# A change to a kernel

A Trainium2 kernel in raw Bass. Each change is traced through the code before it is run; then its result is given, and at the end why.

## The inputs

From the reference program:

~~~python
kernel_name = 'mk_vit_tower_d1_tok_img1024_r4_5d6909'
~~~

The reference program's inputs, by name, type and shape:

~~~text
x: float32 [16, 3, 96, 96]
L0_tok_W: float32 [768, 256]
L0_tok_b: float32 [256]
L0_tok_class_token: float32 [1, 1, 256]
L0_tok_pos_emb: float32 [1, 37, 256]
L0_attn_w_qkv: float32 [256, 768]
L0_attn_w_o: float32 [256, 256]
L0_ffn_w_queries: float32 [256, 256]
L0_ffn_keys: float32 [4, 128, 2, 32]
L0_ffn_down_embed: float32 [4096, 256]
L0_ffn_up_embed: float32 [4096, 256]
L0_ffn_w_gate: float32 [512, 256]
L0_ffn_w_up: float32 [512, 256]
L0_ffn_w_down: float32 [256, 512]
~~~

## The kernel

This version passes the check below. Parts that the changes do not touch are left out, as marked.

~~~python
import concourse.bass as bass
from concourse import mybir
from contextlib import ExitStack
F32 = mybir.dt.float32
F16 = mybir.dt.float16
F32R = mybir.dt.float32r
BF16 = mybir.dt.bfloat16
U32 = mybir.dt.uint32
ALU = mybir.AluOpType
ACT = mybir.ActivationFunctionType
AX = mybir.AxisListType
B, CIN, IMG, PATCH = 16, 3, 96, 16
SIDE = IMG // PATCH
D = 256
S = SIDE * SIDE + 1
T = B * S
KC_TOK = CIN * PATCH * PATCH // 128
KC_OPEN = 3
DC = D // 128
H, DK = 16, 16
QR = 32
RT = 128 // QR
HR = H // RT
PER = 111 // S
GROUPS = [(b, min(PER, B - b)) for b in range(0, B, PER)]
# ... lines 26 to 28 left out
PAIRS = H // 2
FH, NK, FN, TOPK = 4, 128, 32, 8
SLOTS = FH * TOPK
E = 4096
EX = E // NK
INTER = 512
IC = INTER // 128
Q = 4
TT = 32
TILES = -(-T // 128)
TP = TILES * 128
BANK = 512
HALF = T // 2
ACT_HEADS = (1, 2)
POOL_HEADS = (3,)
# ... lines 44 to 50 stand in the diff
NEG = -1e30
C_ID = 0
C_COS = C_ID + 128
C_SIN = C_COS + S
C_CAUSAL = C_SIN + S
C_HEAD = C_CAUSAL + S
C_PAR = C_HEAD + HR
C_IOTA = C_PAR + 2 * DK
C_QUAD = C_IOTA + 128
C_ALL = C_QUAD + Q
def valid(j):
    return min(TT, (T - j * 128) // Q)
def vit_tower(nc, patches, w_tok, pos_rows, add_rows, w_qkv, w_o, wq_t, keys_pairs, down_t, up_e,
              gate_t, up_t, wdown_t, consts, out):
    ctx = ExitStack()
    with ctx:
        def sb(name, shape, dt=F32):
            return ctx.enter_context(nc.sbuf_tensor(name, shape, dt))
        def sem(name):
            return ctx.enter_context(nc.semaphore(name))
# ... lines 71 to 74 left out
        slot_a_words = RING * 2 * Q * EX * ROUND // 2
        w_words = DC * D + 2 * FH // 2 * NK + 2 * TP
        late = sb("late", [128, max(slot_a_words, w_words)])
        A = late[:, 0:slot_a_words].bitcast(F16).rearrange("p (i c a x t) -> p i c a x t", i=RING, c=ROUND // 2, a=2 * Q, x=EX)
# ... lines 79 to 88 left out
        rows = sb("rows", [128, TILES * D])
        hnT = rows[:, 0:DC * T].rearrange("p (k t) -> p k t", k=DC)
        resid = rows[:, :].rearrange("p (j d) -> p j d", j=TILES)
        actT = sb("actT", [128, IC, T])
# ... lines 93 to 100 left out
        sil = big[:, :].rearrange("p (e t) -> p e t", e=EX)
        at = 0
# ... lines 103 to 110 left out
        wtok = early[:, KC_TOK * T:tok_words].rearrange("p (k n) -> p k n", k=KC_TOK)
        kexp = early[:, 0:2 * B * HR * S].rearrange("p (a b h s) -> p a b h s", a=2, b=B, h=HR)
        slot_words = max(14 * D, RING * ROUND * 128 // 2)
        slots_base = nc.sbuf_base
        slots = sb("slots", [128, slot_words])
        slots_h = slots[:, :].bitcast(F16)
        R = slots_h[:, 0:RING * ROUND * 128].rearrange("p (i c y t) -> p i c y t", i=RING, c=ROUND // 2, y=128)
        up_raw = slots[:, 6 * D:10 * D].rearrange("p (k n) -> p k n", k=DC)
        gate_raw = slots[:, 10 * D:14 * D].rearrange("p (k n) -> p k n", k=DC)
        up_hi = nc.alloc_sbuf_tensor_at("up_hi", [128, DC, INTER], F32R, offset=slots_base + 4 * 2 * D)
        up_lo = nc.alloc_sbuf_tensor_at("up_lo", [128, DC, INTER], F32R, offset=slots_base + 4 * 10 * D)
        vT = slots[:, DC * T:3 * DC * T].rearrange("p (k b two s) -> p k b two s", k=DC, b=B, two=2)
        ue_flat = ue[:, :, :].rearrange("p e n -> p (e n)")
        qpad = ue_flat[:, 0:2 * PER * (FULL * ROWS + S)].rearrange("p (a x) -> p a x", a=2)
        vblk = ue_flat[:, 2 * PER * (FULL * ROWS + S):2 * PER * (FULL * ROWS + S) + B * D].rearrange("p (b c) -> p b c", b=B)
        xnT = actT[:, :, :].rearrange("p c t -> p (c t)")[:, 0:DC * T].rearrange("p (k t) -> p k t", k=DC)
        wqkv = part(DC * 3 * D).rearrange("p (k n) -> p k n", k=DC)
        q_left = part(2 * LEFT * S).rearrange("p (a s) -> p a s", a=2)
        wo = part(DC * D).rearrange("p (k n) -> p k n", k=DC)
        posful = part(D)
        addend = part(D)
        h = part(len(GROUPS) * D).rearrange("p (g n) -> p g n", n=D)
        pr = part(2 * H * S).rearrange("p (g h s) -> p g h s", g=2, h=H)
        pT = part(2 * PAIRS * ROWS).rearrange("p (g c r) -> p g c r", g=2, c=PAIRS)
        rot_at = at - 2 * H * S - 2 * PAIRS * ROWS
        rot = big[:, rot_at:rot_at + 4 * T].rearrange("p (i t) -> p i t", i=4)
        oT = part(2 * 2 * ROWS).rearrange("p (g a r) -> p g a r", g=2, a=2)
        xn = sb("xn", [128, 2, D])
        stats = sb("stats", [128, 6])
# ... lines 140 to 146 stand in the diff
        cand = sb("cand", [128, FH, TOPK, TOPK])
        best = sb("best", [128, TILES, FH, TOPK])
        besti = sb("besti", [128, FH, TOPK], U32)
        sel = sb("sel", [128, 2, FH, TOPK], U32)
        self_ = sb("self_", [128, 2, FH, TOPK])
        pick = sb("pick", [128, 2, FH, TOPK])
        oneh = sb("oneh", [128, FH, TOPK, TOPK])
        iota_rep = sb("iota_rep", [128, 128, 2], F16)
        over = sb("over", [128, FH, TOPK])
        ex = sb("ex", [128, TILES, FH, TOPK])
        den = sb("den", [128, TILES, FH])
        pack = sb("pack", [128, TILES, 4, SLOTS], F16)
        packT = sb("packT", [128, TILES, 4, TT], F16)
# ... lines 160 to 170 stand in the diff
        ld_con, ld_pos = sem("ld_con"), sem("ld_pos")
        ld_x = [sem(f"ld_x{k}") for k in range(KC_TOK)]
        ld_wtok = [sem(f"ld_wtok{k}") for k in range(KC_TOK)]
        ld_qkv, ld_wo, ld_nat, ld_ue = sem("ld_qkv"), sem("ld_wo"), sem("ld_nat"), sem("ld_ue")
        ld_de = [sem("ld_de0"), sem("ld_de1")]
        ld_res, st_h = sem("ld_res"), sem("st_h")
        st_out = [sem("st_out0"), sem("st_out1")]
        var_ready, rstd_ready = sem("var_ready"), sem("rstd_ready")
        dve_chain, pool_chain = sem("dve_chain"), sem("pool_chain")
        s_const, s_zero = sem("s_const"), sem("s_zero")
        ld_gate, ld_upw, ld_down = sem("ld_gate"), sem("ld_upw"), sem("ld_down")
        act_gated, gated_lo = sem("act_gated"), sem("gated_lo")
        pe_emb, xn_ready, pe_xn, xnT_ready = sem("pe_emb"), sem("xn_ready"), sem("pe_xn"), sem("xnT_ready")
# ... lines 184 to 190 stand in the diff
            sem("hn_ready"), sem("pe_hn"), sem("hnT_ready"), sem("hn_lo_ready"), sem("h_ready"))
        pe_q, qT_ready, pe_sim, sim_read = sem("pe_q"), sem("qT_ready"), sem("pe_sim"), sem("sim_read")
        pe_gate, pe_gu, gate_act, gu_done = (
            sem("pe_gate"), sem("pe_gu"), sem("gate_act"), sem("gu_done"))
        split_ready = sem("split_ready")
        pe_s, sil_ready = sem("pe_s"), sem("sil_ready")
        lg_ready, lg_exp, slots_ready = sem("lg_ready"), sem("lg_exp"), sem("slots_ready")
        pe_p, g_ready, pe_out, fin_ready = sem("pe_p"), sem("g_ready"), sem("pe_out"), sem("fin_ready")
        rounds = [(j, t0, min(ROUND, valid(j) - t0)) for j in range(TILES) for t0 in range(0, valid(j), ROUND)]
        NG = len(GROUPS)
# ... lines 201 to 207 left out
        def _(sp):
            for k in range(KC_TOK):
                sp.dma_start(patchT[:, k, :], patches[k * 128:(k + 1) * 128, :]).then_inc(ld_x[k], 16)
            sp.dma_start(posful[:, :], pos_rows).then_inc(ld_pos, 16)
            sp.dma_start(addend[:, :], add_rows).then_inc(ld_pos, 16)
            sp.dma_start(wqkv[:, :, :], w_qkv.rearrange("(k p) n -> p k n", p=128)).then_inc(ld_qkv, 16)
            sp.dma_start(wo[:, :, :], w_o.rearrange("(k p) n -> p k n", p=128)).then_inc(ld_wo, 16)
            sp.dma_start(wqT, wq_t.rearrange("(k p) n -> p k n", p=128)).then_inc(ld_nat, 16)
            sp.dma_start(keys2, keys_pairs.rearrange("a p n -> p a n")).then_inc(ld_nat, 16)
            for e2 in range(2):
                load_experts(sp, e2, e2)
            sp.dma_start(downT[:, :, :], wdown_t.rearrange("(c p) n -> p c n", p=128)).then_inc(ld_down, 16)
            sp.wait_ge(pe_v, B // 2)
            sp.dma_start(gate_raw, gate_t.rearrange("(k p) n -> p k n", p=128)).then_inc(ld_gate, 16)
            sp.dma_start(up_raw, up_t.rearrange("(k p) n -> p k n", p=128)).then_inc(ld_upw, 16)
            for gi, (b0, n) in enumerate(GROUPS):
                sp.wait_ge(h_ready, gi + 1)
                sp.dma_start(h_dram[b0 * S:(b0 + n) * S, :], h[0:n * S, gi, :]).then_inc(st_h, 16)
            up_v = up_e.rearrange("(e p) n -> p e n", p=128)
            w = EX // 4
            def load_up(c):
                sp.wait_ge(pe_wo, NG)
                sp.dma_start(ue[:, c * w:(c + 1) * w, :], up_v[:, c * w:(c + 1) * w, :]).then_inc(ld_ue, 16)
            for e2 in range(2, EX // 2):
                sp.wait_ge(split_ready, 2 * (e2 - 1))
                load_experts(sp, e2, e2 % 2)
                if e2 % 4 == 1:
                    load_up(e2 // 4 - 1)
# ... lines 236 to 241 stand in the diff
            for j in range(TILES):
                r = Q * valid(j)
                sp.wait_ge(fin_ready, j + 1)
                sp.dma_start(out[j * 128:j * 128 + r, :], fin[0:r, j % 2, :]).then_inc(st_out[j % 2], 16)
            for i in range(2):
                sp.wait_ge(st_out[i], 16 * len(range(i, TILES, 2)))
        @block.gpsimd
        def _(pool):
            nc.gpsimd.memset(nhalf[:, :], -0.5).then_inc(pool_chain, 1)
            nc.gpsimd.memset(qpad, 0.0).then_inc(s_zero, 1)
            nc.gpsimd.memset(qT[:, :, (TILES - 1) * 128:TP], 0.0).then_inc(s_zero, 1)
            def rstd(i, gi):
                r = GROUPS[gi][1] * S
                pool.wait_ge(var_ready, i + 1)
                nc.gpsimd.tensor_scalar(veps[0:r, i % 2, :], mv[0:r, i % 2, 1:2], EPS, None, ALU.add).then_inc(pool_chain, 1)
                pool.wait_ge(pool_chain, i + 2)
                nc.gpsimd.tensor_tensor(rs[0:r, i % 2, :], veps[0:r, i % 2, :], nhalf[0:r, :], ALU.pow).then_inc(rstd_ready, 1)
            for gi in range(NG):
                rstd(gi, gi)
            for a in range(2):
                pool.wait_ge(kT_ready, a + 1)
                for hh in POOL_HEADS:
# ... lines 264 to 272 stand in the diff
                    pool.wait_ge(pe_s, 2 * (i - SPLITS + 1))
                nc.gpsimd.tensor_copy(de_hi[:, i % SPLITS], de[:, i % 2]).then_inc(split_ready, 1)
                pool.wait_ge(split_ready, 2 * i + 1)
                nc.gpsimd.tensor_tensor(de_lo[:, i % SPLITS], de[:, i % 2], de_hi[:, i % SPLITS].bitcast(F32),
                                        ALU.subtract).then_inc(split_ready, 1)
        @block.scalar
        def _(act):
            for k in range(KC_TOK):
                act.dma_start(wtok[:, k, :], w_tok[k * 128:(k + 1) * 128, :]).then_inc(ld_wtok[k], 16)
# ... lines 282 to 285 left out
            nc.scalar.copy(iota_rep[:, :, :], con[:, C_IOTA:C_IOTA + 128].unsqueeze(2).broadcast_to([128, 128, 2])
                           ).then_inc(s_const, 1)
            def xn_copy(gi):
                b0, n = GROUPS[gi]
                act.wait_ge(pe_xn, gi + 1)
                r = n * S
                nc.scalar.copy(xnT[:, :, b0 * S:b0 * S + r],
                               ps[:, 6 + gi % 2, 0:2 * r].rearrange("p (k t) -> p k t", k=2)).then_inc(xnT_ready, 1)
            for gi in range(NG):
# ... lines 295 to 302 left out
            def spread(a):
                act.wait_ge(kT_ready, a + 1)
                for hh in ACT_HEADS:
                    nc.scalar.mul(kexp[:, a, :, hh, :], kT[:, a, :].rearrange("p (b s) -> p b s", s=S),
                                  con[:, C_HEAD + hh:C_HEAD + hh + 1]).then_inc(kexp_act, 1)
# ... lines 308 to 321 left out
            def exponentials(gi):
                r = GROUPS[gi][1] * S
                act.wait_ge(sc_sub, gi + 1)
                nc.scalar.activation(pr[0:r, gi % 2], pr[0:r, gi % 2], ACT.Exp,
                                     scale=DK ** -0.5).then_inc(exp_done, 1)
            def hn_copy(gi):
# ... lines 328 to 330 left out
                for dst in (hnT, hn_hi):
                    nc.scalar.copy(dst[:, :, b0 * S:b0 * S + r],
                                   ps[:, 6, 256:256 + 2 * r].rearrange("p (k t) -> p k t", k=2)).then_inc(hnT_ready, 1)
# ... lines 334 to 339 left out
            for gi, (b0, n) in enumerate(GROUPS):
# ... lines 341 to 344 left out
                nc.scalar.copy(pT[0:2 * S, gi % 2, :, 0:r].rearrange("p (a c) r -> p a c r", a=2),
                               ps[0:2 * S, 4:6, 0:4 * r].rearrange("p a (c r) -> p a c r", c=4)
                               ).then_inc(pT_ready, 1)
                if gi >= NG - 2:
                    gated_copy(2 * (gi - NG + 2))
# ... lines 350 to 352 left out
                nc.scalar.copy(oT[:, gi % 2, :, 0:r],
                               ps[:, 6, 0:256].rearrange("p (a r) -> p a r", a=2)[:, :, 0:r]).then_inc(oT_ready, 1)
                if gi >= NG - 2:
                    gated_copy(2 * (gi - NG + 2) + 1)
                if gi >= 2:
                    hn_copy(gi - 2)
                if gi + 2 < NG:
                    exponentials(gi + 2)
            hn_copy(NG - 2)
            hn_copy(NG - 1)
            act.wait_ge(s_zero, 2)
            for p in range(2):
                act.wait_ge(pe_q, p + 1)
                nc.scalar.copy(qT[:, p, 0:BANK], ps[:, 2 + 2 * p, :]).then_inc(qT_ready, 1)
                nc.scalar.copy(qT[:, p, BANK:TP].rearrange("p (q t) -> p q t", q=Q)[:, :, 0:valid(TILES - 1)],
                               ps[:, 3 + 2 * p, 0:T - BANK].rearrange("p (q t) -> p q t", q=Q)).then_inc(qT_ready, 1)
            e = 0
# ... lines 370 to 386 stand in the diff
            def chain(ins, then=dve_chain):
                counts[then] = counts.get(then, 0) + 1
                ins.then_inc(then, 1)
                newest[:] = [(then, counts[then])]
            def behind():
                dve.wait_ge(*newest[0])
            def moments(i, rows, src):
                behind()
                chain(nc.vector.bn_stats(stats[0:rows, :], src))
                behind()
                chain(nc.vector.bn_aggr(mv[0:rows, i % 2, :], stats[0:rows, :]), var_ready)
            def scaled(i, rows, src, dst, then):
                dve.wait_ge(rstd_ready, i + 1)
                behind()
                chain(nc.vector.tensor_scalar(dst, src, mv[0:rows, i % 2, 0:1], rs[0:rows, i % 2, :],
                                              ALU.subtract, ALU.mult), then)
            dve.wait_ge(ld_pos, 16 * 2)
            chain(nc.vector.tensor_tensor(posful[0:ROWS, :], posful[0:ROWS, :], addend[0:ROWS, :], ALU.add))
            def token_norm(gi):
                r = GROUPS[gi][1] * S
# ... lines 407 to 409 left out
            for gi, (b0, n) in enumerate(GROUPS):
                r = n * S
                dve.wait_ge(pe_emb, gi + 1)
                behind()
                chain(nc.vector.tensor_tensor(h[0:r, gi, :], ps[0:r, gi, 0:D], posful[0:r, :], ALU.add))
# ... lines 415 to 441 left out
            behind()
            for a in range(2):
                for hh in range(HR):
                    if hh in ACT_HEADS + POOL_HEADS:
                        continue
                    chain(nc.vector.tensor_scalar(kexp[:, a, :, hh, :], kT[:, a, :].rearrange("p (b s) -> p b s", s=S),
                                                  con[:, C_HEAD + hh:C_HEAD + hh + 1], None, ALU.mult), kexp_dve)
            par = con[0:2 * S, C_PAR:C_PAR + 2 * DK].unsqueeze(1).broadcast_to([2 * S, 2 * PAIRS, 2 * DK])
            def values(u):
                dve.wait_ge(pe_v, u + 1)
                chain(nc.vector.tensor_tensor(
                    vblk[0:2 * S, 2 * u:2 * u + 2, :].rearrange("p b (c d) -> p (b c) d", d=2 * DK),
                    ps[0:2 * S, 4 + u % 4, :].rearrange("p (c d) -> p c d", d=2 * DK), par, ALU.mult), v_dve)
            def softmax_front(gi):
                r = GROUPS[gi][1] * S
                dve.wait_ge(pe_sc, gi + 1)
                if gi >= 2:
                    dve.wait_ge(pe_pT, gi - 1)
                sc = ps[0:r, 0:RT, 0:HR * S].rearrange("p a (h s) -> p a h s", s=S)
                behind()
                chain(nc.vector.tensor_reduce(red[0:r, 0, :].rearrange("p (a h) -> p a h", a=RT), sc, AX.X, ALU.max))
                behind()
                chain(nc.vector.tensor_tensor(pr[0:r, gi % 2].rearrange("p (a h) s -> p a h s", a=RT), sc,
                                              red[0:r, 0, :].rearrange("p (a h) -> p a h", a=RT).unsqueeze(3)
                                              .broadcast_to([r, RT, HR, S]), ALU.subtract), sc_sub)
            def softmax_back(gi):
                r = GROUPS[gi][1] * S
                dve.wait_ge(exp_done, gi + 1)
# ... lines 470 to 480 stand in the diff
                behind()
                chain(nc.vector.tensor_tensor(h[0:r, gi, :], ps[0:r, 7, 0:D], h[0:r, gi, :], ALU.add), h_ready)
                moments(NG + gi, r, h[0:r, gi, :])
            def hidden_norm(gi):
                r = GROUPS[gi][1] * S
                if gi >= 2:
                    dve.wait_ge(pe_hn, gi - 1)
                scaled(NG + gi, r, h[0:r, gi, :], xn[0:r, gi % 2, :], hn_ready)
            def gated_rest(u):
                dve.wait_ge(act_gated, u + 1)
                raw, hi, lo = ((gate_raw, gate_hi, gate_lo), (up_raw, up_hi, up_lo))[u // 2]
                behind()
                chain(nc.vector.tensor_tensor(lo[:, u % 2, :], raw[:, u % 2, :], hi[:, u % 2, :].bitcast(F32),
                                              ALU.subtract), gated_lo)
# ... lines 495 to 501 left out
            for gi in range(1, NG):
# ... lines 503 to 505 left out
                if gi + 1 < NG:
# ... lines 507 to 511 left out
            hidden_norm(NG - 2)
            hidden(NG - 1)
            gated_rest(2)
            hidden_norm(NG - 1)
            gated_rest(3)
            for groups in (range(NG - 1), range(NG - 1, NG)):
                dve.wait_ge(hnT_ready, 2 * (groups.stop))
                cols = slice(groups.start * ROWS, min(T, groups.stop * ROWS))
                chain(nc.vector.tensor_tensor(hn_lo[:, :, cols], hnT[:, :, cols], hn_hi[:, :, cols].bitcast(F32),
                                              ALU.subtract), hn_lo_ready)
            iota8 = con[:, C_IOTA:C_IOTA + TOPK]
            def by_pairs(row):
                return row.rearrange("p (c t) -> p c t", t=2)
            def build_slots(i):
# ... lines 526 to 532 stand in the diff
                s_i = i % RING
                behind()
                chain(nc.vector.tensor_tensor(eqx[:, 0:c], iota_rep[:, 0:EX, :].unsqueeze(1).broadcast_to([128, c, EX, 2]),
                                              by_pairs(packT[:, j, 0, t0:t0 + w]).unsqueeze(2)
                                              .broadcast_to([128, c, EX, 2]), ALU.is_equal))
                chain(nc.vector.tensor_tensor(R[:, s_i, 0:c], iota_rep[:, :, :].unsqueeze(1).broadcast_to([128, c, 128, 2]),
                                              by_pairs(packT[:, j, 1, t0:t0 + w]).unsqueeze(2)
                                              .broadcast_to([128, c, 128, 2]), ALU.is_equal))
                behind()
                chain(nc.vector.tensor_tensor(
                    A[:, s_i, 0:c],
# ... lines 544 to 561 stand in the diff
                                              top[:, 0].unsqueeze(3).broadcast_to([128, FH, TOPK, TOPK]),
                                              top[:, 1].unsqueeze(2).broadcast_to([128, FH, TOPK, TOPK]), ALU.add))
                behind()
                cf = cand[:, :, :, :].rearrange("p h i j -> p h (i j)")
                for hh in range(FH):
                    chain(nc.vector.max(best[:, j, hh, :], cf[:, hh, :]))
# ... lines 568 to 578 stand in the diff
                chain(nc.vector.tensor_copy(self_[:, :, :, :], sel[:, :, :, :]))
                for p in range(2):
                    behind()
                    chain(nc.vector.tensor_tensor(oneh[:, :, :, :],
                                                  self_[:, p].unsqueeze(3).broadcast_to([128, FH, TOPK, TOPK]),
                                                  iota8.unsqueeze(1).unsqueeze(1).broadcast_to([128, FH, TOPK, TOPK]),
                                                  ALU.is_equal))
                    behind()
                    chain(nc.vector.tensor_tensor(oneh[:, :, :, :], oneh[:, :, :, :],
                                                  topf[:, p].unsqueeze(2).broadcast_to([128, FH, TOPK, TOPK]),
                                                  ALU.mult))
                    behind()
                    chain(nc.vector.tensor_reduce(pick[:, p], oneh[:, :, :, :], AX.X, ALU.add))
                behind()
                chain(nc.vector.tensor_scalar(over[:, :, :], pick[:, 0], float(EX), float(NK - 1), ALU.is_ge, ALU.mult))
                chain(nc.vector.tensor_scalar(pack[:, j, 0, :].rearrange("p (h k) -> p h k", h=FH), pick[:, 0],
                                              float(EX - 1), None, ALU.min))
# ... lines 596 to 631 stand in the diff
            n_p = 0
            def finish(j):
                v = valid(j)
                dve.wait_ge(pe_out, j + 1)
                if j == 0:
                    dve.wait_ge(ld_res, 16 * TILES)
                if j >= 2:
                    dve.wait_ge(st_out[j % 2], 16 * (j // 2))
                chain(nc.vector.scalar_tensor_tensor(fin[0:Q * v, j % 2, :], ps[0:Q * v, 4 + j % 2, 0:D],
                                                     1.0 / WSCALE, resid[0:Q * v, j, :], ALU.mult, ALU.add),
                      fin_ready)
            for i, (j, t0, w) in enumerate(rounds):
                dve.wait_ge(pe_p, i + 1)
                pv = flat(2 * (i % 2), Q * EX * w).rearrange("p (t q e) -> p q e t", e=EX, q=Q)
                dst = sil[:, :, j * 128:j * 128 + Q * valid(j)].rearrange("p e (q t) -> p q e t", q=Q)
                dst = dst[:, :, :, t0:t0 + w]
                behind()
                chain(nc.vector.tensor_tensor(dst, pv, dst, ALU.mult), g_ready)
                if i == RING - 1:
                    for ahead in range(RING, 2 * RING):
# ... lines 652 to 657 stand in the diff
        @block.tensor
        def _(pe):
            mm, tr = nc.tensor.matmul, nc.tensor.transpose
            def rows_T(gi, ready, bank, done, col=0):
                r = GROUPS[gi][1] * S
                pe.wait_ge(ready, gi + 1)
                for k in range(DC):
                    last = tr(ps[:, bank, col + k * r:col + (k + 1) * r], xn[0:r, gi % 2, k * 128:(k + 1) * 128],
                              ident[0:r, 0:r])
                last.then_inc(done, 1)
            def embed(gi, k):
                b0, n = GROUPS[gi]
                r = n * S
                return mm(ps[0:r, gi, 0:D], patchT[:, k, b0 * S:b0 * S + r], wtok[:, k, :],
# ... lines 672 to 676 left out
            for k in range(KC_OPEN):
                pe.wait_ge(ld_x[k], 16)
                pe.wait_ge(ld_wtok[k], 16)
                for gi in range(NG):
# ... lines 681 to 684 left out
            for gi in range(NG):
                for k in range(KC_OPEN, KC_TOK):
                    last = embed(gi, k)
                last.then_inc(pe_emb, 1)
# ... lines 689 to 691 left out
            def rope_input(t, a, odd):
                base = (D, 0)[t]
                for k in range(DC):
                    last = mm(ps[:, 4 * t + 2 * a + odd, 0:HALF], wqkv[:, k, base + odd:base + D:2],
# ... lines 696 to 703 left out
            pe.wait_ge(xn_ready, NG)
# ... lines 705 to 707 left out
            pe.wait_ge(xnT_ready, NG)
# ... lines 709 to 713 left out
            for c in range(DC):
                for a in range(2):
                    for k in range(DC):
                        last = mm(ps[:, 2 * c + a, 0:HALF], wqkv[:, k, 2 * D + c * 128:2 * D + (c + 1) * 128],
                                  xnT[:, k, a * HALF:(a + 1) * HALF], start=(k == 0), stop=(k == DC - 1))
                last.then_inc(pe_vT, 1)
            def values(u):
                for i in range(2):
                    b = 2 * u + i
                    for c in range(DC):
                        last = tr(ps[0:2 * S, 4 + u % 4, i * D + c * 128:i * D + (c + 1) * 128],
                                  vT[:, c, b, :, :].rearrange("p two s -> p (two s)"), ident)
                last.then_inc(pe_v, 1)
            def scores(gi):
                b0, n = GROUPS[gi]
                r = n * S
                if gi >= 1:
                    pe.wait_ge(sc_sub, gi)
# ... lines 732 to 734 left out
                for b in range(n):
                    w0 = (b * FULL + gi) * ROWS
                    for a in range(2):
                        for i in range(RT):
                            own = slice(QR * i, QR * (i + 1))
                            last = mm(ps[0:r, i, 0:HR * S],
# ... lines 741 to 743 left out
                last.then_inc(pe_sc, 1)
            def probs_T(gi):
                r = GROUPS[gi][1] * S
                pe.wait_ge(prob_ready, gi + 1)
                if gi >= 1:
                    pe.wait_ge(pT_ready, gi)
                for c in range(PAIRS):
                    last = tr(ps[0:2 * S, 4 + c // 4, (c % 4) * r:(c % 4 + 1) * r],
                              pr[0:r, gi % 2, 2 * c:2 * c + 2, :].rearrange("p h s -> p (h s)"), ident[0:r, 0:r])
                last.then_inc(pe_pT, 1)
            def attend(gi):
# ... lines 755 to 758 left out
                for i in range(n):
                    for c in range(PAIRS):
                        p0 = 32 * (c % 4)
                        col = 128 * (c // 4) + i * S
                        last = mm(ps[p0:p0 + 32, 6, col:col + S],
# ... lines 764 to 766 left out
                last.then_inc(pe_o, 1)
# ... lines 768 to 770 left out
            def project(gi):
# ... lines 772 to 775 left out
                for k in range(DC):
                    last = mm(ps[0:r, 7, 0:D], oT[:, gi % 2, k, 0:r], wo[:, k, :], start=(k == 0),
                              stop=(k == DC - 1))
                last.then_inc(pe_wo, 1)
# ... lines 780 to 801 left out
            for gi in range(NG):
# ... lines 803 to 805 left out
                if gi + 2 < NG:
# ... lines 807 to 809 left out
            hidden_T(NG - 2)
            hidden_T(NG - 1)
            pe.wait_ge(hnT_ready, 2 * NG)
            pe.wait_ge(ld_nat, 16 * 2)
            for p in range(2):
                for a in range(2):
                    for k in range(DC):
                        cols = (slice(0, BANK), slice(BANK, T))[a]
                        last = mm(ps[:, 2 + 2 * p + a, 0:cols.stop - cols.start], wqT[:, k, p * 128:(p + 1) * 128],
                                  hnT[:, k, cols],
# ... lines 820 to 831 stand in the diff
            def gated(bank, w, c, done):
                hi, lo = w
                for a in range(2):
                    parts = [(wt, src, k) for k in range(DC) for wt, src in ((hi, hn_hi), (hi, hn_lo), (lo, hn_hi))]
                    for n, (wt, src, k) in enumerate(parts):
                        last = mm(ps[:, bank + a, 0:HALF], wt[:, k, c * 128:(c + 1) * 128],
                                  src[:, k, a * HALF:(a + 1) * HALF], start=(n == 0), stop=(n == len(parts) - 1))
                last.then_inc(done, 1)
            pe.wait_ge(hn_lo_ready, 2)
# ... lines 841 to 852 stand in the diff
                        parts = [(half, src, k) for k in range(DC)
# ... lines 854 to 876 stand in the diff
                acc = ps[0:Q * v, 4 + j % 2, 0:D]
                if lo == 0:
                    if j == 0:
                        pe.wait_ge(sil_ready, EX)
                        pe.wait_ge(ld_ue, 16 * 4)
                        pe.wait_ge(ld_down, 16)
                    if j >= 2:
                        pe.wait_ge(fin_ready, j - 1)
                    for c in range(IC):
                        mm(acc, actT[:, c, j * 128:j * 128 + Q * v], downT[:, c, :], start=(c == 0), stop=False)
                    pe.wait_ge(g_ready, n_g)
                for e in range(lo, hi):
                    last = mm(acc, sil[:, e, j * 128:j * 128 + Q * v], ue[:, e, :], start=False, stop=(e == EX - 1))
                if hi == EX:
                    last.then_inc(pe_out, 1)
            for j in range(TILES):
                n_g, done = n_p, 0
                n_r = -(-valid(j) // ROUND)
                for i in range(n_r):
                    if j >= 1:
                        hi = EX * (i + 1) // n_r
                        experts(j - 1, done, hi, n_g)
# ... lines 899 to 906 stand in the diff
                        dense = flat(2 * (n_p % 2), 2 * BANK)[:, Q * EX * t:Q * EX * (t + 1)]
                        for a in range(2):
                            last = mm(dense, R[:, n_p % RING, t // 2, :, t % 2],
                                      A[:, n_p % RING, t // 2, Q * a:Q * (a + 1), :, t % 2]
                                      .rearrange("p q x -> p (q x)"),
                                      start=(a == 0), stop=(a == 1))
                    last.then_inc(pe_p, 1)
                    n_p += 1
            experts(TILES - 1, 0, EX, n_p)
def constants():
# ... lines 917 to 919 left out
    half = DK // 2
    freq = (1.0 / np.float32(10000.0) ** (np.arange(half, dtype=np.float32) / half)).astype(np.float32)
    ang = (np.arange(S, dtype=np.float32)[None, :] * freq[:, None]).astype(np.float32)
    pair = np.arange(128) % half
# ... lines 924 to 927 left out
    c[:, C_HEAD:C_HEAD + HR] = np.arange(HR)[None, :] == (np.arange(128) % QR // half)[:, None]
    c[:, C_PAR:C_PAR + 2 * DK] = (np.arange(2 * DK) // DK)[None, :] == (np.arange(128) // S)[:, None]
    c[:, C_IOTA:C_IOTA + 128] = np.arange(128)[None, :]
    c[:, C_QUAD:C_QUAD + Q] = np.arange(Q)[None, :] == (np.arange(128) // SLOTS)[:, None]
# ... lines 932 to 943 left out
    for hh in range(FH):
# ... lines 945 to 969 left out
~~~

## The check

Each version is built for the chip and then run in the instruction-level simulator with its race detector on. The run must end, and the outputs must be finite and agree with the reference within bounds. A version can fail by a data race, a semaphore race, a deadlock, NaN or inf, wrong values, a read of memory that it has not written, or a refusal by the build. The simulator fills memory that was never written with NaN and refuses most reads of bytes that still belong to an earlier tile. The race detector takes semaphore waits and drains, with what follows from them, as order. Queue order serves between TensorE's matmuls and transposes, except in the row-tile case below; on another engine it does not order a compute instruction's write after an earlier compute instruction's read, whatever the distance. It also counts as data races, when nothing orders them, two engines on one PSUM bank and 32-partition quadrant, reads included; two matmuls from different row tiles of one tiling mode into one bank and quadrant; and two Pool instructions in which different Q7 cores both read or both write the same 16 partitions, the cores being counted from each operand's start partition. A wait on an engine's compute instruction covers its earlier compute instructions. Most reads of SBUF or PSUM bytes last written under another tensor's name are refused, padding included.

## Change 1, to the kernel above

~~~diff
--- before.py
+++ after.py
@@ -44,7 +44,8 @@
 SEGS = [4, 4, 4, 4, 16]
 ROUND = 8
 RING = 4
-SIM_BANKS = (6, 0)
+GATED = 16
+EXP_AT = 25
 SPLITS = 4
 EPS = 1e-5
 WSCALE = float(2 ** 14)
@@ -140,7 +141,7 @@
         mv = sb("mv", [128, 2, 2])
         rs = sb("rs", [128, 2, 1])
         veps, nhalf = sb("veps", [128, 2, 1]), sb("nhalf", [128, 1])
-        red = sb("red", [128, 3, H])
+        red = sb("red", [128, 4, H])
         top = sb("top", [128, 2, FH, TOPK])
         topi = sb("topi", [128, 2, FH, TOPK], U32)
         topf = sb("topf", [128, 2, FH, TOPK])
@@ -160,11 +161,13 @@
         eqx = sb("eqx", [128, ROUND // 2, EX, 2], F16)
         wsel = sb("wsel", [128, TILES, TT // 2, 2, Q, 2], F16)
         fin = xn
-        sg = slots[:, 6 * D:6 * D + T]
+        sg = (slots[:, 6 * D:6 * D + T], rows[:, 0:T])
         kT = slots[:, 0:DC * T].rearrange("p (a t) -> p a t", a=DC)
         ps = ctx.enter_context(nc.psum_tensor("ps", [128, 8, 512], F32))
         def flat(bank, width):
             return ps[:, bank:bank + 2, :].rearrange("p a c -> p (a c)")[:, 0:width]
+        def dense_bank(e):
+            return 2 + 2 * (e % 2) if e < GATED else (2, 4, 0)[(e - GATED) % 3]
         def halves(tile):
             return tile.rearrange("p (a t) -> p a t", a=2)
         h_dram = nc.dram_tensor("h_scratch", (T, D), F32, kind="Internal").ap()
@@ -184,7 +187,8 @@
         kexp_pool, q_ready, pe_qk, rope_done, kT_ready, kexp_dve, kexp_act = (
             sem("kexp_pool"), sem("q_ready"), sem("pe_qk"), sem("rope_done"), sem("kT_ready"), sem("kexp_dve"), sem("kexp_act"))
         pe_vT, vT_ready, pe_v, v_dve, v_act = sem("pe_vT"), sem("vT_ready"), sem("pe_v"), sem("v_dve"), sem("v_act")
-        pe_sc, sc_sub, exp_done, prob_ready = sem("pe_sc"), sem("sc_sub"), sem("exp_done"), sem("prob_ready")
+        pe_sc, sc_sub, exp_done, prob_ready, rden_ready = (
+            sem("pe_sc"), sem("sc_sub"), sem("exp_done"), sem("prob_ready"), sem("rden_ready"))
         pe_pT, pT_ready, pe_o, oT_ready, pe_wo = (
             sem("pe_pT"), sem("pT_ready"), sem("pe_o"), sem("oT_ready"), sem("pe_wo"))
         hn_ready, pe_hn, hnT_ready, hn_lo_ready, h_ready = (
@@ -236,6 +240,7 @@
             load_up(3)
             sp.wait_ge(st_h, 16 * NG)
             sp.wait_ge(pe_s, EX)
+            sp.wait_ge(gu_done, IC)
             for j in range(TILES):
                 r = Q * valid(j)
                 sp.dma_start(resid[0:r, j, :], h_dram[j * 128:j * 128 + r, :]).then_inc(ld_res, 16)
@@ -264,9 +269,18 @@
                     head = con[:, C_HEAD + hh:C_HEAD + hh + 1].unsqueeze(2).broadcast_to([128, B, S])
                     nc.gpsimd.tensor_tensor(kexp[:, a, :, hh, :], kT[:, a, :].rearrange("p (b s) -> p b s", s=S),
                                             head, ALU.mult).then_inc(kexp_pool, 1)
+            def probabilities(gi):
+                r = GROUPS[gi][1] * S
+                pool.wait_ge(rden_ready, gi + 1)
+                nc.gpsimd.tensor_tensor(pr[0:r, gi % 2], pr[0:r, gi % 2],
+                                        red[0:r, 2 + gi % 2, :].unsqueeze(2).broadcast_to([r, H, S]),
+                                        ALU.mult).then_inc(prob_ready, 1)
             for i in range(EX // 2):
                 if i == 2:
+                    probabilities(0)
                     for gi in range(NG):
+                        if gi + 1 < NG:
+                            probabilities(gi + 1)
                         rstd(NG + gi, gi)
                 pool.wait_ge(ld_de[i % 2], 16 * (i // 2 + 1))
                 if i >= SPLITS:
@@ -370,17 +384,19 @@
             act.wait_ge(st_h, 16 * NG)
             for j, seg in enumerate(SEGS):
                 for i in range(seg):
-                    if j == TILES - 1 and i == 5:
+                    if e == EXP_AT:
                         act.wait_ge(lg_ready, 1)
-                        nc.scalar.activation(ex[:, :, :, :], ex[:, :, :, :], ACT.Exp).then_inc(lg_exp, 1)
+                        nc.scalar.activation(ex[:, 0:IC], ex[:, 0:IC], ACT.Exp).then_inc(lg_exp, 1)
                     act.wait_ge(pe_s, e + 1)
-                    nc.scalar.activation(halves(sil[:, e, :]), ps[:, 2 + 2 * (e % 2):4 + 2 * (e % 2), 0:HALF], ACT.Silu).then_inc(sil_ready, 1)
+                    nc.scalar.activation(halves(sil[:, e, :]), ps[:, dense_bank(e):dense_bank(e) + 2, 0:HALF], ACT.Silu).then_inc(sil_ready, 1)
                     e += 1
                 if j < IC:
                     act.wait_ge(pe_gate, j + 1)
-                    if j >= 1:
-                        act.wait_ge(gu_done, j)
-                    nc.scalar.activation(halves(sg), ps[:, 2:4, 0:HALF], ACT.Silu).then_inc(gate_act, 1)
+                    if j >= 2:
+                        act.wait_ge(gu_done, j - 1)
+                    nc.scalar.activation(halves(sg[j % 2]), ps[:, 2:4, 0:HALF], ACT.Silu).then_inc(gate_act, 1)
+            act.wait_ge(lg_ready, 2)
+            nc.scalar.activation(ex[:, IC:TILES], ex[:, IC:TILES], ACT.Exp).then_inc(lg_exp, 1)
         @block.vector
         def _(dve):
             counts, newest = {}, []
@@ -470,11 +486,9 @@
                 behind()
                 chain(nc.vector.tensor_reduce(red[0:r, 1, :], pr[0:r, gi % 2], AX.X, ALU.add))
                 behind()
-                chain(nc.vector.reciprocal(red[0:r, 2, :], red[0:r, 1, :]))
-                behind()
-                chain(nc.vector.tensor_tensor(pr[0:r, gi % 2], pr[0:r, gi % 2],
-                                              red[0:r, 2, :].unsqueeze(2).broadcast_to([r, H, S]), ALU.mult),
-                      prob_ready)
+                if gi >= 2:
+                    dve.wait_ge(prob_ready, gi - 1)
+                chain(nc.vector.reciprocal(red[0:r, 2 + gi % 2, :], red[0:r, 1, :]), rden_ready)
             def hidden(gi):
                 r = GROUPS[gi][1] * S
                 dve.wait_ge(pe_wo, gi + 1)
@@ -526,7 +540,7 @@
                 j, t0, w = rounds[i]
                 c = w // 2
                 if i == 0:
-                    dve.wait_ge(pe_sim, TILES)
+                    dve.wait_ge(pe_sim, IC + 1)
                     dve.wait_ge(pe_gu, IC)
                 if i >= RING:
                     dve.wait_ge(pe_p, i - RING + 1)
@@ -544,18 +558,17 @@
                     eqx[:, 0:c].unsqueeze(2).broadcast_to([128, c, 2 * Q, EX, 2]),
                     wsel[:, j, t0 // 2:t0 // 2 + c].rearrange("p c a q t -> p c (a q) t").unsqueeze(3)
                     .broadcast_to([128, c, 2 * Q, EX, 2]), ALU.mult), slots_ready)
-            for j in range(TILES):
-                for p in range(2):
-                    dve.wait_ge(pe_sim, j + 1)
-                    at = SIM_BANKS[j % 2]
-                    simv = ps[:, at:at + 2, p * 2 * NK:(p + 1) * 2 * NK].rearrange("p a (h k) -> p a h k", h=2)
-                    behind()
-                    for hh in range(FH):
-                        chain(nc.vector.max(top[:, p, hh, :], simv[:, hh // 2, hh % 2]))
-                    behind()
-                    for hh in range(FH):
-                        chain(nc.vector.max_index(topi[:, p, hh, :], top[:, p, hh, :], simv[:, hh // 2, hh % 2]),
-                              sim_read if hh == FH - 1 else dve_chain)
+            def best_keys(j, p):
+                dve.wait_ge(pe_sim, j + 1)
+                simv = ps[:, 6:8, p * 2 * NK:(p + 1) * 2 * NK].rearrange("p a (h k) -> p a h k", h=2)
+                behind()
+                for hh in range(FH):
+                    chain(nc.vector.max(top[:, p, hh, :], simv[:, hh // 2, hh % 2]))
+                behind()
+                for hh in range(FH):
+                    chain(nc.vector.max_index(topi[:, p, hh, :], top[:, p, hh, :], simv[:, hh // 2, hh % 2]),
+                          sim_read if hh == FH - 1 else dve_chain)
+            def best_pairs(j):
                 behind()
                 chain(nc.vector.tensor_copy(topf[:, :, :, :], topi[:, :, :, :]))
                 chain(nc.vector.tensor_tensor(cand[:, :, :, :],
@@ -568,11 +581,8 @@
                 behind()
                 for hh in range(FH):
                     chain(nc.vector.max_index(besti[:, hh, :], best[:, j, hh, :], cf[:, hh, :]))
-                behind()
-                if j == TILES - 1:
-                    chain(nc.vector.tensor_tensor(ex[:, :, :, :], best[:, :, :, :],
-                                                  best[:, :, :, 0:1].broadcast_to([128, TILES, FH, TOPK]),
-                                                  ALU.subtract), lg_ready)
+            def places(j):
+                behind()
                 chain(nc.vector.tensor_scalar(sel[:, 0], besti[:, :, :], 3, None, ALU.logical_shift_right))
                 chain(nc.vector.tensor_scalar(sel[:, 1], besti[:, :, :], TOPK - 1, None, ALU.bitwise_and))
                 behind()
@@ -596,36 +606,52 @@
                 behind()
                 chain(nc.vector.tensor_tensor(pack[:, j, 1, :].rearrange("p (h k) -> p h k", h=FH), pick[:, 1],
                                               over[:, :, :], ALU.max))
-                if j < IC:
-                    dve.wait_ge(gate_act, j + 1)
-                    dve.wait_ge(pe_gu, j + 1)
-                    chain(nc.vector.scalar_tensor_tensor(halves(actT[:, j, :]), halves(sg), WSCALE,
-                                                         ps[:, 4:6, 0:HALF], ALU.mult, ALU.mult), gu_done)
-            dve.wait_ge(lg_exp, 1)
-            exf = ex[:, :, :, :].rearrange("p j h k -> p (j h) k")
-            denf = den[:, :, :].rearrange("p j h -> p (j h)")
-            chain(nc.vector.tensor_reduce(denf, exf, AX.X, ALU.add))
-            behind()
-            chain(nc.vector.reciprocal(denf, denf))
-            behind()
-            chain(nc.vector.scalar_tensor_tensor(exf, exf, WSCALE,
-                                                 denf.unsqueeze(2).broadcast_to([128, TILES * FH, TOPK]),
-                                                 ALU.mult, ALU.mult))
-            behind()
-            wj = ex[:, :, :, :].rearrange("p j h k -> p j (h k)")
-            chain(nc.vector.tensor_copy(pack[:, :, 2, :], wj))
-            behind()
-            chain(nc.vector.tensor_tensor(pack[:, :, 3, :], wj, pack[:, :, 2, :], ALU.subtract))
-            behind()
-            chain(nc.vector.transpose(packT[:, :, :, :].rearrange("p j a t -> p (j a t)"),
-                                      pack[:, :, :, :].rearrange("p j a s -> p (j a s)")))
-            behind()
+            def gated_product(j):
+                dve.wait_ge(gate_act, j + 1)
+                dve.wait_ge(pe_gu, j + 1)
+                chain(nc.vector.scalar_tensor_tensor(halves(actT[:, j, :]), halves(sg[j % 2]), WSCALE,
+                                                     ps[:, 0:2, 0:HALF], ALU.mult, ALU.mult), gu_done)
+            def logits(lo, hi):
+                behind()
+                chain(nc.vector.tensor_tensor(ex[:, lo:hi], best[:, lo:hi],
+                                              best[:, lo:hi, :, 0:1].broadcast_to([128, hi - lo, FH, TOPK]),
+                                              ALU.subtract), lg_ready)
             own = con[:, C_QUAD:C_QUAD + Q].unsqueeze(1).unsqueeze(3).broadcast_to([128, TT // 2, Q, 2])
-            for j in range(TILES):
-                for a in range(2):
-                    chain(nc.vector.tensor_tensor(wsel[:, j, :, a], own,
-                                                  by_pairs(packT[:, j, 2 + a, :]).unsqueeze(2)
-                                                  .broadcast_to([128, TT // 2, Q, 2]), ALU.mult))
+            def weights(lo, hi, n_exp):
+                dve.wait_ge(lg_exp, n_exp)
+                exf = ex[:, lo:hi].rearrange("p j h k -> p (j h) k")
+                denf = den[:, lo:hi].rearrange("p j h -> p (j h)")
+                behind()
+                chain(nc.vector.tensor_reduce(denf, exf, AX.X, ALU.add))
+                behind()
+                chain(nc.vector.reciprocal(denf, denf))
+                behind()
+                chain(nc.vector.scalar_tensor_tensor(exf, exf, WSCALE,
+                                                     denf.unsqueeze(2).broadcast_to([128, (hi - lo) * FH, TOPK]),
+                                                     ALU.mult, ALU.mult))
+                behind()
+                wj = ex[:, lo:hi].rearrange("p j h k -> p j (h k)")
+                chain(nc.vector.tensor_copy(pack[:, lo:hi, 2, :], wj))
+                behind()
+                chain(nc.vector.tensor_tensor(pack[:, lo:hi, 3, :], wj, pack[:, lo:hi, 2, :], ALU.subtract))
+                behind()
+                chain(nc.vector.transpose(packT[:, lo:hi].rearrange("p j a t -> p (j a t)"),
+                                          pack[:, lo:hi].rearrange("p j a s -> p (j a s)")))
+                behind()
+                for j in range(lo, hi):
+                    for a in range(2):
+                        chain(nc.vector.tensor_tensor(wsel[:, j, :, a], own,
+                                                      by_pairs(packT[:, j, 2 + a, :]).unsqueeze(2)
+                                                      .broadcast_to([128, TT // 2, Q, 2]), ALU.mult))
+            for j in range(IC):
+                best_keys(j, 0)
+                best_keys(j, 1)
+                best_pairs(j)
+                if j == IC - 1:
+                    logits(0, IC)
+                places(j)
+                gated_product(j)
+            weights(0, IC, 1)
             for i in range(RING):
                 build_slots(i)
             dve.wait_ge(sil_ready, EX)
@@ -652,6 +678,17 @@
                         build_slots(ahead)
                 elif RING <= i < len(rounds) - RING:
                     build_slots(i + RING)
+                if i == 4:
+                    best_keys(IC, 0)
+                elif i == 5:
+                    best_keys(IC, 1)
+                elif i == 7:
+                    best_pairs(IC)
+                    logits(IC, TILES)
+                elif i == 9:
+                    places(IC)
+                elif i == 10:
+                    weights(IC, TILES, 2)
                 if t0 + w == valid(j) and j >= 1:
                     finish(j - 1)
             finish(TILES - 1)
@@ -820,12 +857,12 @@
                                   start=(k == 0), stop=(k == DC - 1))
                 last.then_inc(pe_q, 1)
             def sims(j):
-                if j >= 2:
-                    pe.wait_ge(sim_read, 2 * (j - 1))
+                if j >= 1:
+                    pe.wait_ge(sim_read, 2 * j)
                 for p in range(2):
                     for i in range(2):
                         own = slice(2 * FN * i, 2 * FN * (i + 1))
-                        last = mm(ps[:, SIM_BANKS[j % 2] + i, p * 2 * NK:(p + 1) * 2 * NK],
+                        last = mm(ps[:, 6 + i, p * 2 * NK:(p + 1) * 2 * NK],
                                   qT[own, p, j * 128:(j + 1) * 128], keys2[own, p, :], start=True, stop=True)
                 last.then_inc(pe_sim, 1)
             pe.wait_ge(qT_ready, 2)
@@ -841,12 +878,14 @@
             e = 0
             for j, seg in enumerate(SEGS):
                 for i in range(seg):
-                    if j >= 1 and i < 2:
-                        pe.wait_ge((gate_act, gu_done)[i], j)
+                    if j >= 1 and i == 0:
+                        pe.wait_ge(gate_act, j)
+                    if e == GATED + 2:
+                        pe.wait_ge(gu_done, IC)
                     if e % 2 == 0:
                         pe.wait_ge(split_ready, 2 * (e // 2 + 1))
                     if e >= 2:
-                        pe.wait_ge(sil_ready, e - 1)
+                        pe.wait_ge(sil_ready, e - 1 if e < GATED + 3 else e - 2)
                     if e == 1:
                         pe.wait_ge(qT_ready, 4)
                     for a in range(2):
@@ -854,23 +893,22 @@
                                  for half, src in ((de_hi, hn_hi), (de_hi, hn_lo), (de_lo, hn_hi))]
                         own = slice(128 * (e % 2), 128 * (e % 2) + 128)
                         for n, (half, src, k) in enumerate(parts):
-                            last = mm(ps[:, 2 + 2 * (e % 2) + a, 0:HALF], half[:, (e // 2) % SPLITS, k, own],
+                            last = mm(ps[:, dense_bank(e) + a, 0:HALF], half[:, (e // 2) % SPLITS, k, own],
                                       src[:, k, a * HALF:(a + 1) * HALF], start=(n == 0), stop=(n == len(parts) - 1))
                     last.then_inc(pe_s, 1)
                     if e == 1:
                         sims(0)
-                    if e == 3:
-                        sims(1)
                     e += 1
                 if j < IC:
                     pe.wait_ge(sil_ready, e - 1)
                     if j == 0:
                         pe.wait_ge(gated_lo, 2 * DC)
                     gated(2, (gate_hi, gate_lo), j, pe_gate)
-                    pe.wait_ge(sil_ready, e)
-                    gated(4, (up_hi, up_lo), j, pe_gu)
-                if j + 2 < TILES:
-                    sims(j + 2)
+                    if j >= 1:
+                        pe.wait_ge(gu_done, j)
+                    gated(0, (up_hi, up_lo), j, pe_gu)
+                if j + 1 < TILES:
+                    sims(j + 1)
             n_p = 0
             def experts(j, lo, hi, n_g):
                 v = valid(j)
@@ -899,8 +937,8 @@
                         done = hi
                     w = min(ROUND, valid(j) - i * ROUND)
                     pe.wait_ge(slots_ready, n_p + 1)
-                    if n_p == 1:
-                        pe.wait_ge(sil_ready, EX - 1)
+                    if n_p < 2:
+                        pe.wait_ge(sil_ready, EX - 1 + n_p)
                     if n_p >= 2:
                         pe.wait_ge(g_ready, n_p - 1)
                     for t in range(w):
~~~

### Trace

1. Diff in order.
- Constants: `SIM_BANKS` goes; `GATED = 16` and `EXP_AT = 25` come. `red` has 4 rows.
- `sg` becomes two buffers: slots words 1536..2127 and rows words 0..591. `dense_bank(e)` picks the PSUM pair. New semaphore `rden_ready`.
- SP: the resid loads also wait `gu_done` IC.
- Pool: `probabilities(gi)` scales `pr` and increments `prob_ready`.
- Act: exp of `ex` is split 0:4 and 4:5; silu reads `dense_bank(e)`; the gate wait moves to `gu_done, j - 1`.
- DVE: the reciprocal goes to `red[.., 2 + gi % 2]`; tile work is cut into functions; tile 4 moves into the round loop.
- PE: sims always use banks 6,7; the up product uses 0,1; dense experts rotate over three pairs; start waits change.

2. Sizes: S=37, T=592, TILES=5, NG=6, IC=4, EX=32, `valid(4)`=20. Rounds are 4·4+3=19. `red` grows by 64 bytes per partition, and the total cannot be formed here.

3. Pool softmax. Is the exponent data ready? DVE waits `exp_done`, reduces `pr`, passes `behind()`, then issues the reciprocal with `rden_ready`. Pool's `pool.wait_ge(rden_ready, gi + 1)` therefore follows both Act's write and DVE's read of `pr`. For gi=2 the reciprocal rewrites red row 2 after `prob_ready` 1, which is Pool's read for gi=0; gi=5 waits 4, which covers gi=3. The next DVE write of `pr[gi%2]` waits `pe_pT`, and PE transposes only after `prob_ready`. Operands are fp32 in SBUF, all starting at partition 0, so each Q7 core keeps its own 16 partitions. PSUM is not touched.

4. Can Pool's order lock up? It is prob0, prob1, rstd6, prob2, rstd7, prob3, rstd8, prob4, rstd9, prob5, rstd10, rstd11. prob(k) needs `rstd(NG+k-2)` done first, hence hidden(k-2), hence project(k-2). Act at trip gi calls `hn_copy(gi - 2)`, needing rstd(NG+gi-2), which lies behind prob(gi-1); that exponential is older. The main attention loops of DVE (lines 503-511) and PE (803-809) are left out. The printed tail, `hidden_norm(NG - 2)` then `hidden(NG - 1)`, shows hidden 4 done inside the loop. That fits a two-group lag, and no printed line closes a cycle. Pool's splits i=0,1 come first; their loads are issued by SP before `pe_v`, with the body of `load_experts` left out. Those splits already had to finish before rstd6.

5. `sg[1]` overlaps `hnT` (rows 0..1183). Readers of hnT are the q matmuls and the hn_lo subtract. Act waited `pe_q` 2; PE waits `hn_lo_ready` 2 before the gated and dense products, and Act's gate j=1 waits `pe_gate` 2. Both readers are finished. The resid loads overwrite rows only after `gu_done` 4. For j=2, Act waits `gu_done` 1, the product that read sg[0]; for j=3 it waits 2, which covers sg[1].

6. `sg[0]` against R slot 3 (words 1536..2047): R is written after gated_product(3), `weights` with its `behind()`, and more waits. The sg[0] read is complete. Its former use as up_raw ended before `gated_lo` 4, which PE awaits before the first gate. Both views carry the name slots.

7. Banks in the gated phase. Gate in 2,3 at end of segment j: last expert there is e-2, and `sil_ready, e - 1` covers it. Expert 4j on bank 2 waits `gate_act` j. Expert 4j+1 on bank 4 waits sil_ready 4j, covering expert 4j-1. The removed `gu_done` wait at i=1 guarded the up product in bank 4, which is now elsewhere. Up in 0,1 waits `gu_done` j from j=1. For j=0 the last readers of banks 0,1 were softmax subtractions, which precede the hnT_ready PE awaited.

8. Banks from e=16: 2,4,0,2,4,0... e=16 waits gate_act 4. e=17 waits sil_ready 16, covering e=15. e=18 on bank 0 waits `gu_done` 4. e=19 waits sil_ready 17, covering e=16 on bank 2. e=31 on bank 2 waits 29, covering e=28. Is the threshold one trip off? `GATED + 3` is 19, the first trip with a same-phase predecessor three back, and e=18 still waits 17. It holds.

9. Hand-over to rounds. Round 0 uses banks 0,1, last dense expert e=30: wait 31. Round 1 uses 2,3, last e=31: wait 32. The tile 0 accumulator in bank 4 waits sil_ready 32. The fifth sims stay in 6,7 during the rounds, while rounds and accumulators use 0..5, so DVE's late reads meet no other engine.

10. Sims. sims(0) after e=1; sims(j) for j=1..4 after segment j-1, waiting `sim_read` 2j, i.e. both key halves of tile j-1. DVE reads tile j after `pe_sim` j+1. Row tile 0 writes only bank 6 and row tile 64 only bank 7. For deadlock: sims(4) needs best_keys(3), which follows gated_product(2), which needs pe_gu 3; all come earlier in PE order. PE's up j waits `gu_done` j, needing sims(j-1), already issued.

11. Act at e=25 waits `lg_ready` 1. logits(0,4) needs sims(3), issued after segment 2; no cycle. DVE's weights(0,4) waits `lg_exp` 1, while PE at e≥18 needs only `gu_done` 4, already given by DVE. build_slots(0) waits `pe_sim` 5, so qT and keys under A are finished.

12. Tile 4 in the rounds. Keys at i=4 and 5, pairs and logits at 7, places at 9, weights at 10. Its first slots are round 16, built at i=12. weights at 10 waits `lg_exp` 2; Act, past its loop, waits `lg_ready` 2 from i=7. Rounds 4..7 are built at i=3, and 8..18 at i=4..14, so none is missed. Round 15 belongs to tile 3.

13. DVE same-engine hazards. Is queue order being relied on? `best_keys`, `best_pairs`, `logits`, `places` and the reduce in `weights` each open with `behind()`, which waits on the newest increment and so covers all earlier ones. The transpose of `packT[:, lo:hi]` handles whole 32-column blocks: 16 for tiles 0..3, 4 for tile 4. pack rows 0 and 1 of tile 4 are written at i=9, before it reads them. Build_slots' printed `behind()` lines precede the reading of wsel.

14. Weighing. No printed line yields a fault. The riskiest new accesses are Act's write of `sg[1]` over hnT, closed by `hn_lo_ready` 2 ahead of `pe_gate`, and the three-pair rotation, closed by `e - 1 if e < GATED + 3 else e - 2`. Residual doubt sits in the left-out attention ordering around Pool. The forecast is a pass.

Verdict before the run: it passes the check (chance of passing: 86 in 100).

### Result

The version passed the check. It also gave the right result on a Trainium2 chip.

## Why change 1 passed

A near version failed with a data race:

~~~text
PsumBankConflict: PSUM bank conflict (core 0): Activation READ(ps) and the earlier PE WRITE(ps) both use PSUM bank 0, partitions 0-31, and nothing orders them: the earlier instruction is PE instruction #971 and engine Activation is only synchronized with PE instructions through #952.
Prior Instruction I-2398 :  PE Matmult out=[dt.float32@ps_set+384:[[4096, 128], [1, 128]]] in=[dt.float16@late_set+513:[[8192, 128], [2, 128]], dt.float16@slots_set+257:[[7168, 128], [2, 128]]] start_tensor_calc=True stop_tensor_calc=False tile_size=(128, 128) tile_position=(0, 0) 
[cut]
~~~

From that version to this one:

~~~diff
--- before.py
+++ after.py
@@ -667,6 +667,4 @@
                                                      1.0 / WSCALE, resid[0:Q * v, j, :], ALU.mult, ALU.add),
                       fin_ready)
-            last_tile = {4: lambda: best_keys(IC, 0), 5: lambda: best_keys(IC, 1), 7: lambda: best_pairs(IC),
-                         8: lambda: logits(IC, TILES), 9: lambda: places(IC), 10: lambda: weights(IC, TILES, 2)}
             for i, (j, t0, w) in enumerate(rounds):
                 dve.wait_ge(pe_p, i + 1)
@@ -681,6 +679,15 @@
                 elif RING <= i < len(rounds) - RING:
                     build_slots(i + RING)
-                if i in last_tile:
-                    last_tile[i]()
+                if i == 4:
+                    best_keys(IC, 0)
+                elif i == 5:
+                    best_keys(IC, 1)
+                elif i == 7:
+                    best_pairs(IC)
+                    logits(IC, TILES)
+                elif i == 9:
+                    places(IC)
+                elif i == 10:
+                    weights(IC, TILES, 2)
                 if t0 + w == valid(j) and j >= 1:
                     finish(j - 1)
@@ -931,6 +938,6 @@
                     w = min(ROUND, valid(j) - i * ROUND)
                     pe.wait_ge(slots_ready, n_p + 1)
-                    if n_p == 1:
-                        pe.wait_ge(sil_ready, EX - 1)
+                    if n_p < 2:
+                        pe.wait_ge(sil_ready, EX - 1 + n_p)
                     if n_p >= 2:
                         pe.wait_ge(g_ready, n_p - 1)
~~~

The easiest place to break was the hand-over from dense experts to rounds. `dense_bank(e)` now gives expert 30 the pair 0,1, since (30 − 16) % 3 = 2. Act reads that pair in its Silu. Round 0 writes the same pair, as `dense = flat(2 * (n_p % 2), 2 * BANK)` shows with n_p = 0.

`slots_ready` 1 does not order the two: the first `build_slots` waits `pe_sim` and `pe_gu`, and `dve.wait_ge(sil_ready, EX)` comes after the first RING builds. Expert 31 itself waits only `sil_ready` 29. The line that keeps it right is `pe.wait_ge(sil_ready, EX - 1 + n_p)` under `if n_p < 2`. It gives 31 for round 0, past expert 30's Silu, and 32 for round 1, past expert 31's Silu on pair 2,3.

The near version waited only at n_p == 1. Its message names a PE write at ps+384 in bank 0. That is 128·3, so t = 3 of a round, with fp16 operands at slots+257 and late+513, which fit ring slot 0. The Act read is expert 30's Silu by count: Act is synchronized with PE only through #952, and the 19 instructions from there to #971 are expert 31's 12 matmuls and the first 7 of round 0, the seventh being t = 3 with start set. The other difference, the last tile's calls with `logits` moved from trip 8 to 7, adds no wait on PE.

The deciding rule is the message's bank-and-quadrant conflict, which the Trainium skill also states as a PSUM collision on hardware.

The trace in hindsight. The forecast was right. Step 9 decided it: "last dense expert e=30: wait 31", then 32 for round 1. Step 14 ranked the rotation and `sg[1]` above this hand-over, which the near run shows to be the live risk.

Step 11 is false in "PE at e≥18 needs only `gu_done` 4": those trips also wait `sil_ready`, and the even ones `split_ready`. The absence of a cycle survives, because `lg_ready` 1 depends on `sims(3)`, issued before expert 16.

Left-out lines: step 4 on the attention loops, step 7 on the last readers of banks 0,1 at j = 0, and step 11 on qT and keys lying under A. The pass settles the doubt about Pool's order for the checker, and the chip run gave the right result.

To carry over. When a rotation of PSUM banks gains a pair that the next phase writes first, recompute which instruction last reads each pair, and check that the next phase's first write to every pair, trip 0 included, waits for that read.
